# A change to a kernel

A Trainium2 kernel in raw Bass. Each change is traced through the code before it is run; then its result is given, and at the end why.

## The inputs

The reference program's inputs, by name, type and shape:

~~~text
x: float32 [4, 512, 256]
ctx_1024: float32 [4, 64, 256]
L0_attn_q_weight: float32 [256, 16, 16]
L0_attn_v_weight: float32 [256, 16, 16]
L0_attn_out_w: float32 [256, 256]
L0_attn_out_b: float32 [256]
L0_xattn_Wq: float32 [256, 1024]
L0_xattn_bq: float32 [1024]
L0_xattn_Wk: float32 [256, 1024]
L0_xattn_bk: float32 [1024]
L0_xattn_Wv: float32 [256, 1024]
L0_xattn_bv: float32 [1024]
L0_xattn_Wo: float32 [1024, 256]
L0_xattn_bo: float32 [256]
L0_ffn_Ws: float32 [256, 8]
L0_ffn_bs: float32 [8]
L0_ffn_W1: float32 [8, 256, 1024]
L0_ffn_b1: float32 [8, 1024]
L0_ffn_W2: float32 [8, 1024, 256]
L0_ffn_b2: float32 [8, 256]
~~~

## The kernel

This version passes the check below. Parts that the changes do not touch are left out, as marked.

~~~python
def build_program(nc, A, out):
    import concourse.bass as bass
    from concourse import mybir
    from concourse.alu_op_type import AluOpType as ALU
    from contextlib import ExitStack
    import numpy as np
    F32, F32R, BF16 = mybir.dt.float32, mybir.dt.float32r, mybir.dt.bfloat16
    I32, U32 = mybir.dt.int32, mybir.dt.uint32
    ACT = mybir.ActivationFunctionType
    AX = mybir.AxisListType
    P = 128
    T, B, D = A["x"].shape
    ROWS = T * B
    NT = ROWS // P
    NJ = B // P
    MC = D // P
    HS = A["L0_attn_q_weight"].shape[1]
    HD = D // HS
    CB, CK, _ = A["ctx_1024"].shape
# ... lines 20 to 23 left out
    E = A["L0_ffn_Ws"].shape[1]
    CAP = ROWS // E
    F = A["L0_ffn_W1"].shape[2]
    FC = F // P
    NH = CAP // P
# ... lines 29 to 31 left out
    SEARCHES = NBITS // 2
# ... lines 33 to 35 left out
    NV = 5
# ... lines 37 to 46 left out
    class At:
# ... lines 48 to 52 left out
        def within(self, count):
            return not isinstance(self.n, int) or 0 <= self.n < count
        @property
        def slot(self):
# ... lines 57 to 63 left out
    def wait(eng, sem, value):
        if isinstance(value, int) and value <= 0:
            return
        eng.wait_ge(sem, value)
    class Order:
        def __init__(self, eng, sem):
            self.eng, self.sem, self.base, self.k = eng, sem, 0, 0
        def __call__(self, ins):
            self.k += 1
            ins.then_inc(self.sem, 1)
            self.eng.wait_ge(self.sem, self.base + self.k)
# ... lines 75 to 81 left out
    with ctx:
        sem = lambda name: ctx.enter_context(nc.semaphore(name))
        def region(tensors, stack=None):
            got = [(stack or ctx).enter_context(nc.sbuf_tensor(n, s, d)) for n, s, d in tensors]
            return got if len(got) > 1 else got[0]
# ... lines 87 to 97 left out
        blk_ones, blk_tri = region([("blk_ones", [P, P], BF16), ("blk_tri", [P, P], BF16)])
        one_col = region([("one_col", [P, 2], F32)])
        neg_half = region([("neg_half", [P, NT], F32)])
        eps_col, warm = region([("eps_col", [P, 1], F32), ("warm", [P, 1], F32)])
        bias_cols, b1_cols = region([("bias_cols", [P, 3 * NC], F32), ("b1_cols", [P, E * FC], F32)])
        bo_bc, ws_sb, bs_bc = region([("bo_bc", [P, D], F32), ("ws_sb", [P, MC, E], F32), ("bs_bc", [P, E], F32)])
        stats, mv, rstd = region([("stats", [P, NT, 6], F32), ("mv", [P, NT, 2], F32), ("rstd", [P, NT], F32)])
        nmean = region([("nmean", [P, NT], F32)])
        stats3, mv3, rstd3 = region([("stats3", [P, 2, 6], F32), ("mv3", [P, 2, 2], F32), ("rstd3", [P, 2], F32)])
        mx, sums, rsum = region([("mx", [P, 2, HX], F32), ("sums", [P, 2, HX], F32), ("rsum", [P, 2, HX], F32)])
        gates, idx = region([("gates", [P, E, NH], F32), ("idx", [P, E, NH], U32)])
# ... lines 109 to 116 stand in the diff
        nmean3, neg_one = region([("nmean3", [P, 2], F32), ("neg_one", [P, 1], F32)])
        kT = region([("kT", [P, 2, CB * CK], F32)])
        (X,), (onehot, iota_rep, xg) = overlay(
            [("X", [P, NT, D], F32)],
            [("onehot", [P, 2, P, NT], BF16), ("iota_rep", [P, P, NT], BF16), ("xg", [P, 2, NH, D], F32)])
        (V_T,), (h_hi, h_lo) = overlay(
            [("V_T", [P, NC, CB, CK], F32)],
            [("h_hi", [P, FC, CAP], F32R), ("h_lo", [P, FC, CAP], F32R)])
# ... lines 125 to 144 left out
        (WqT, mixT, _, ctxT, Wv, Wo), late, ffn = overlay(
            [("WqT", [P, NC, D], F32), ("mixT", [P, MC, T, P], F32), ("room", [P, 2 * D], F32),
             ("ctxT", [P, MC, CB * CK], F32), ("Wv", [P, MC, HK], F32),
             ("Wo", [P, NC, D], F32)],
            [("prob", [P, 2, HX, CK], F32), ("xn2", [P, 2, D], F32), ("xT_hi", [P, 2, MC, P], F32R),
             ("xT_lo", [P, 2, MC, P], F32R), ("xn3", [P, 2, D], F32),
             ("PT_hi", [P, 2, NC, P], F32R), ("PT_lo", [P, 2, NC, P], F32R)],
# ... lines 152 to 165 stand in the diff
        banks += [q_banks[:, 2 * m:2 * m + 2].rearrange("p a n -> p (a n)") for m in range(2)]
        banks += [bank(i) for i in range(4, 8)]
        ex = banks[7][:, 0:(NP + 1) * HS].rearrange("p (a h) -> p a h", h=HS)
        den = banks[7][:, 128:128 + T * HS].rearrange("p (a h) -> p a h", h=HS)
        rden = banks[7][:, 256:256 + T * HS].rearrange("p (a h) -> p a h", h=HS)
        ld_x = [sem(f"ld_x{j}") for j in range(NJ)]
        ld = {n: sem(f"ld_{n}") for n in ("cols", "ctx", "wqa", "attw", "outb", "small", "wq", "wk", "wv")}
        xn3_stored = sem("xn3_stored")
        x2_stored = sem("x2_stored")
        ident_ready, mask_ready, consts_ready, ones_ready = (
            sem(n) for n in ("ident_ready", "mask_ready", "consts_ready", "ones_ready"))
        pool_order, dve_order, powers = sem("pool_order"), sem("dve_order"), sem("powers")
        full = [sem(f"full{b}") for b in range(8)]
        cols_ready, ctxT_ready, owT_ready, MT_ready, Nw_ready = (
            sem(n) for n in ("cols_ready", "ctxT_ready", "owT_ready", "MT_ready", "Nw_ready"))
        WqT_ready, bq_placed, kv_ready = (
            sem(n) for n in ("WqT_ready", "bq_placed", "kv_ready"))
        G_hi_ready, G_ready = (sem(n) for n in ("G_hi_ready", "G_ready"))
        V_ready = sem("V_ready")
        H_hi_ready, H_ready = sem("H_hi_ready"), sem("H_ready")
        var1_ready, rstd1_ready, xn1_ready, xnT_ready, q_ready = (
            sem(n) for n in ("var1_ready", "rstd1_ready", "xn1_ready", "xnT_ready", "q_ready"))
        dif_ready, sq_ready, dist_ready, ex_ready, weighted, summed, scaled, mixed, mixT_ready = (
            sem(n) for n in ("dif_ready", "sq_ready", "dist_ready", "ex_ready", "weighted", "summed", "scaled",
                             "mixed", "mixT_ready"))
        xb_ready, x1_ready, var2_ready, rstd2_ready = (
            sem(n) for n in ("xb_ready", "x1_ready", "var2_ready", "rstd2_ready"))
# ... lines 193 to 202 left out
        def block_turns(what, j):
            bank, by = {"T": (0, xnT_ready), "M": (0, mixT_ready), "q": (2, dif_ready), "y": (0, x1_ready)}[what]
# ... lines 205 to 239 left out
        v3 = lambda ap, a: ap.rearrange("p (a n) -> p a n", a=a)
        raw = lambda ap: ap.bitcast(F32)
# ... lines 242 to 248 left out
        def sp_part1(sp):
            def load_x(j):
                sp.dma_start(X[:, j::NJ, :], x_rows[:, j::NJ, :]).then_inc(ld_x[j], 16)
            load_x(0)
            sp.dma_start(wqa[:], wq_s).then_inc(ld["wqa"], 16)
            load_x(1)
            sp.dma_start(ctx_sb, ctx_rows).then_inc(ld["ctx"], 16)
            sp.dma_start(owa, ow_s).then_inc(ld["attw"], 16)
            sp.dma_start(wva, wv_s).then_inc(ld["attw"], 16)
            load_x(2)
            sp.dma_start(Wq[:], chunked(A["L0_xattn_Wq"])).then_inc(ld["wq"], 16)
            load_x(3)
            sp.dma_start(Wk[:], chunked(A["L0_xattn_Wk"])).then_inc(ld["wk"], 16)
            sp.dma_start(Wv[:], chunked(A["L0_xattn_Wv"])).then_inc(ld["wv"], 16)
            sp.dma_start(Wo[:], chunked(A["L0_xattn_Wo"])).then_inc(xn3_stored, 16)
# ... lines 264 to 279 left out
        def pool_more_tables(pool, order):
# ... lines 281 to 291 left out
            for r in range(SEARCHES):
                ins = g.memset(trials_f[:, r, 1:2], float(4 ** (SEARCHES - 1 - r)))
# ... lines 294 to 303 left out
            g.tensor_scalar(blk_half[:], blk_ones[:], 0.5, None, ALU.mult).then_inc(consts_ready, 1)
        def pool_part1(pool, order):
            g = nc.gpsimd
            power = Order(pool, powers)
            def inverse_std(tiles, var_ready, n, done):
# ... lines 309 to 313 left out
                g.tensor_scalar(nmean[:, tiles], nmean[:, tiles], -1.0, None, ALU.mult).then_inc(done, 1)
# ... lines 315 to 321 left out
            for s in range(NJ):
                if s >= 1:
                    pool.wait_ge(scaled, s)
                    g.tensor_tensor(acc[:], acc[:], q[:, (s - 1) % 2], ALU.add).then_inc(mixed, 1)
                pool.wait_ge(xn1_ready, T * (s + 1))
                g.tensor_tensor(X[:, s::NJ, :], X[:, s::NJ, :],
                                outb_bc[:].unsqueeze(1).to_broadcast([P, T, D]), ALU.add).then_inc(xb_ready, 1)
# ... lines 329 to 333 left out
            g.tensor_tensor(acc[:], acc[:], q[:, (NJ - 1) % 2], ALU.add).then_inc(mixed, 1)
# ... lines 335 to 341 left out
        def act_part1(act):
# ... lines 343 to 351 left out
            def xnT_evac(j):
                for m in range(MC):
                    ps = bank_full(act, f"T{j}{m}")
                    a.activation(xnT[:, m], v3(ps[:], T), ACT.Copy).then_inc(xnT_ready, 1)
            def q_evac(j, *halves):
                if j >= 2:
                    act.wait_ge(mixed, j - 1)
                for m in halves or range(2):
                    ps = bank_full(act, f"q{j}{m}")
                    a.activation(q[:, j % 2, 2 * m:2 * m + 2], v3(ps[:], 2), ACT.Copy).then_inc(q_ready, 1)
# ... lines 362 to 387 left out
            def mixT_evac(j):
                for m in range(MC):
                    ps = bank_full(act, f"M{j}{m}")
                    a.activation(mixT[:, m], v3(ps[:], T), ACT.Copy).then_inc(mixT_ready, 1)
            def G_evac(c):
                for h in range(2):
                    ps = bank_full(act, f"G{c}{h}")
                    a.activation(of_head(G_hi, c, h), by_chunk(ps), ACT.Copy, scale=DK ** -0.5).then_inc(G_hi_ready, 1)
# ... lines 396 to 408 left out
            a.activation(ctxT[:], v3(ps[:], MC), ACT.Copy).then_inc(ctxT_ready, 1)
# ... lines 410 to 414 left out
            a.activation(owT[:], v3(ps[:], MC), ACT.Copy).then_inc(owT_ready, 1)
            ps = bank_full(act, "cols")
            a.activation(bias_cols[:], ps[:, 0:3 * NC], ACT.Copy).then_inc(cols_ready, 1)
# ... lines 418 to 456 left out
        def dve_part1(dve, order):
            v = nc.vector
            def statistics(j, var_ready):
                for t in range(T):
                    ins = v.bn_stats(stats[:, t * NJ + j, :], X[:, t * NJ + j, :])
                order(ins)
                for t in range(T):
                    ins = v.bn_aggr(mv[:, t * NJ + j, :], stats[:, t * NJ + j, :])
# ... lines 465 to 472 left out
            def WqT_evac(k):
                ps = v3(bank_full(dve, f"WqT{k}")[:], 2)
                for c in range(2):
                    ins = v.tensor_scalar(WqT[:, 2 * k + c, 0:D - 1], ps[:, c, 0:D - 1], ps[:, c, D - 1:D], None,
# ... lines 477 to 499 left out
            def distances(s):
# ... lines 501 to 503 left out
                v.tensor_reduce(dist[:].rearrange("p a h -> p (a h)"),
                                sq[:].rearrange("p a (h d) -> p (a h) d", d=HD), AX.X, ALU.add).then_inc(dist_ready, 1)
            def weigh(s):
                dve.wait_ge(ex_ready, s + 1)
                for t, first, step in ((0, 0, 1), (1, 4, 1), (2, 1, 2), (3, 2, 1)):
                    ins = v.tensor_reduce(den[:, t], ex[:, first:first + 2 * step + 1:step].rearrange("p a h -> p h a"),
# ... lines 510 to 515 left out
                v.tensor_tensor(by_head(w), by_head(w),
                                ex[:, 0:NP].rearrange("p a h -> p (a h)").unsqueeze(2).to_broadcast([P, NP * HS, HD]),
                                ALU.mult).then_inc(weighted, 1)
# ... lines 519 to 521 left out
            for t in range(1, T):
                i = t * NJ
                v.tensor_scalar(xn1[:, t], X[:, i], mv[:, i, 0:1], rstd[:, i:i + 1], ALU.subtract,
                                ALU.mult).then_inc(xn1_ready, 1)
# ... lines 526 to 534 left out
            v.tensor_tensor(MTs[:], v3(ps[:, 0:MC * P], MC), mask16[:].unsqueeze(1).to_broadcast([P, MC, P]),
                            ALU.mult).then_inc(MT_ready, 1)
# ... lines 537 to 574 left out
            v.memset(masks[:, 1:2], (1 << LOW_BITS) - 1).then_inc(ones_ready, 1)
# ... lines 576 to 710 left out
        LEAD_T, LEAD, LAG = 3, 2, 1
        steps = lambda a, b: [At(0, k, NJ) for k in range(a, b)]
        DONE = LAG + 1
# ... lines 714 to 723 left out
        def pe_H(pe):
            t = nc.tensor
            def H_chunk(c):
                if c == 0:
                    pe.wait_ge(xn3_stored, 16)
# ... lines 729 to 737 left out
        def act_H(act):
            a = nc.scalar
            def H_chunk(c):
                for m in range(2):
                    ps = bank_full(act, f"H{c}{m}")
                    a.activation(H_hi[:, 2 * m:2 * m + 2, c], v3(ps[:], 2), ACT.Copy).then_inc(H_hi_ready, 1)
            return H_chunk
        def dve_H(dve):
            def H_chunk(c):
                for m in range(2):
                    ps = bank_full(dve, f"H{c}{m}")
                    dve.wait_ge(H_hi_ready, 2 * c + m + 1)
                    nc.vector.tensor_tensor(H_lo[:, 2 * m:2 * m + 2, c], v3(ps[:], 2), raw(H_hi[:, 2 * m:2 * m + 2, c]),
                                            ALU.subtract).then_inc(H_ready, 1)
            return H_chunk
        xn2_ready, T_full, xT_hi_ready, xT_ready = (sem(n) for n in ("xn2_ready", "T_full", "xT_hi_ready", "xT_ready"))
        scores_full, max_ready, shifted, exp_ready, rsum_ready, prob_ready = (
            sem(n) for n in ("scores_full", "max_ready", "shifted", "exp_ready", "rsum_ready", "prob_ready"))
        PT_full, PT_hi_ready, PT_ready = sem("PT_full"), sem("PT_hi_ready"), sem("PT_ready")
# ... lines 757 to 762 stand in the diff
            t.matmul(out_ps, hi, rhs_lo, start=False, stop=False)
            return t.matmul(out_ps, lo, rhs_hi, start=False, stop=last_one)
        def pe_step(pe, k):
            t = nc.tensor
            nxt, new, cur, done = k + LEAD_T, k + LEAD, k, k + (-DONE)
# ... lines 768 to 770 left out
            if cur.within(NT):
                s, n = cur.slot, cur.n
                pe.wait_ge(prob_ready, n + 1)
                wait(pe, PT_ready, 2 * n)
# ... lines 775 to 782 left out
            if nxt.within(NT):
                s, n = nxt.slot, nxt.n
                pe.wait_ge(xn2_ready, n + 1)
                wait(pe, xT_ready, n)
                for m in range(MC):
# ... lines 788 to 794 stand in the diff
                    mm = t.transpose(banks[6][:, D + m * P:D + (m + 1) * P], xn3[:, s, m * P:(m + 1) * P], ident[:])
            mm.then_inc(T_full, 1)
            if new.within(NT):
                s, n, b = new.slot, new.n, new.group
                pe.wait_ge(xT_ready, n + 1)
                wait(pe, shifted, n - 1)
                if n < 2:
                    pe.wait_ge(H_ready, max(H_last[2 * s:2 * s + 2]))
                for g in range(2):
                    cols = slice(g * 512, (g + 1) * 512)
# ... lines 805 to 808 left out
            if cur.within(NT):
                s, n, b = cur.slot, cur.n, cur.group
                wait(pe, x2_ready, n)
# ... lines 812 to 830 left out
        def act_step(act, k, H_chunk):
            a = nc.scalar
            ahead, nxt, new, cur, old, done = k + LEAD_T + 1, k + LEAD_T, k + LEAD, k, k + (-LAG), k + (-DONE)
            if cur.within(NT):
                s, n = cur.slot, cur.n
                for g in range(2):
                    act.wait_ge(PT_full, 2 * n + g + 1)
                    a.activation(PT_hi[:, s, 4 * g:4 * g + 4], v3(banks[4 + g][:], 4), ACT.Copy).then_inc(PT_hi_ready, 1)
            if done.within(NT):
                s, n = done.slot, done.n
                act.wait_ge(T_full, n + DONE + LEAD_T + 1)
                a.activation(xn3T[:, s], v3(banks[6][:, D:2 * D], MC), ACT.Copy).then_inc(xn3T_ready, 1)
            if nxt.within(NT):
                s, n = nxt.slot, nxt.n
                act.wait_ge(T_full, n + 1)
                wait(act, scores_full, n - 1)
                a.activation(xT_hi[:, s], v3(banks[6][:, 0:D], MC), ACT.Copy).then_inc(xT_hi_ready, 1)
            if ahead.within(NT) and ahead.n >= len(H_STEPS):
                s, n = ahead.slot, ahead.n
                act.wait_ge(T_full, n - 1)
                a.activation(xn2[:, s, 0:D - 1], X[:, n, 0:D - 1], ACT.Identity, bias=nmean[:, n:n + 1],
# ... lines 852 to 858 stand in the diff
                a.activation(xn3[:, s], X[:, n, :], ACT.Identity, bias=nmean3[:, s:s + 1],
                             scale=rstd3[:, s:s + 1]).then_inc(xn3_ready, 1)
            if new.within(NT):
                s, n = new.slot, new.n
                if k in H_STEPS and k.n in H_BEFORE_EXP:
                    H_chunk(H_BEFORE_EXP[k.n])
                act.wait_ge(shifted, n + 1)
                a.activation(prob[:, s], prob[:, s], ACT.Exp).then_inc(exp_ready, 1)
        def pool_step(pool, k, order):
            g = nc.gpsimd
            nxt, old, normed = k + LEAD_T, k + (-LAG), k + 1
            if old.within(NT):
# ... lines 871 to 880 stand in the diff
                g.tensor_tensor(prob[:, s], prob[:, s], rsum[:, s].unsqueeze(2).to_broadcast([P, HX, CK]),
                                ALU.mult).then_inc(prob_ready, 1)
            if nxt.within(NT):
                n = nxt.n
                pool.wait_ge(xn2_ready, n + 1)
                g.tensor_tensor(X[:, n, :], X[:, n, :], bo_bc[:], ALU.add).then_inc(x1b_ready, 1)
# ... lines 887 to 889 left out
        W1_loaded, W2_loaded = ([sem(f"{w}_loaded{p}") for p in range(PLACES)] for w in ("W1", "W2"))
        W1_hi_ready, W2_hi_ready, W1_ready, W2_ready, W1_late, W2_late = (
            sem(n) for n in ("W1_hi_ready", "W2_hi_ready", "W1_ready", "W2_ready", "W1_late", "W2_late"))
# ... lines 893 to 904 left out
        def W_high(act, nth):
            e, j, part = half(nth)
            p = e % PLACES
            if j < 2:
                act.wait_ge(scores_full, NJ * (e + 1))
                act.wait_ge(W1_loaded[p], 16)
                nc.scalar.activation(W1_hi[:, part, p], W1_raw[:, part, p], ACT.Copy).then_inc(W1_hi_ready, 1)
            else:
                act.wait_ge(out_full, NJ * (e + 1))
                act.wait_ge(W2_loaded[p], 16)
                nc.scalar.activation(W2_hi[:, p, part], W2_raw[:, p, part], ACT.Copy).then_inc(W2_hi_ready, 1)
        def W_low(pool, nth):
            e, j, part = half(nth)
# ... lines 918 to 922 left out
            nc.gpsimd.tensor_tensor(lo[at], W[at], raw(hi[at]), ALU.subtract).then_inc(ready, 1)
        def dve_step(dve, k, order):
            v = nc.vector
            nxt, new, cur, old, normed = k + LEAD_T, k + LEAD, k, k + (-LAG), k + 1
            if old.within(NT):
# ... lines 928 to 930 left out
                v.tensor_tensor(X[:, n, :], banks[7][:, 0:D], X[:, n, :], ALU.add).then_inc(x2_ready, 1)
                dve.wait_ge(x2_ready, n + 1)
            def PT_low():
                for g in range(2):
                    dve.wait_ge(PT_hi_ready, 2 * cur.n + g + 1)
                    c = slice(4 * g, 4 * g + 4)
                    v.tensor_tensor(PT_lo[:, cur.slot, c], v3(banks[4 + g][:], 4), raw(PT_hi[:, cur.slot, c]),
                                    ALU.subtract).then_inc(PT_ready, 1)
            if not new.within(NT):
# ... lines 940 to 945 stand in the diff
                    dve.wait_ge(exp_ready, normed.n + 1)
                    order(v.tensor_reduce(sums[:, normed.slot], prob[:, normed.slot], AX.X, ALU.add))
                    v.reciprocal(rsum[:, normed.slot], sums[:, normed.slot]).then_inc(rsum_ready, 1)
            else:
                if normed.within(NT):
                    dve.wait_ge(exp_ready, normed.n + 1)
                    last = v.tensor_reduce(sums[:, normed.slot], prob[:, normed.slot], AX.X, ALU.add)
                if old.within(NT):
                    last = v.bn_stats(stats3[:, s], X[:, n, :])
                if old.within(NT) or normed.within(NT):
                    order(last)
                if normed.within(NT):
                    v.reciprocal(rsum[:, normed.slot], sums[:, normed.slot]).then_inc(rsum_ready, 1)
                if old.within(NT):
                    v.bn_aggr(mv3[:, s], stats3[:, s]).then_inc(var3_ready, 1)
                if cur.within(NT):
                    PT_low()
            if nxt.within(NT):
                s, n = nxt.slot, nxt.n
                dve.wait_ge(xT_hi_ready, n + 1)
                v.tensor_tensor(xT_lo[:, s], v3(banks[6][:, 0:D], MC), raw(xT_hi[:, s]), ALU.subtract).then_inc(xT_ready, 1)
            if new.within(NT):
                s, n = new.slot, new.n
                dve.wait_ge(scores_full, n + 1)
                wait(dve, PT_full, 2 * (n - 1))
                for g in range(2):
                    hs = slice(8 * g, 8 * g + 8)
                    ps = v3(sc(s)[g][:], 8)
                    v.tensor_reduce(mx[:, s, hs], ps, AX.X, ALU.max).then_inc(max_ready, 1)
                for g in range(2):
                    hs = slice(8 * g, 8 * g + 8)
                    ps = v3(sc(s)[g][:], 8)
                    dve.wait_ge(max_ready, 2 * n + g + 1)
                    ins = v.tensor_tensor(prob[:, s, hs], ps, mx[:, s, hs].unsqueeze(2).to_broadcast([P, 8, CK]),
                                          ALU.subtract)
# ... lines 981 to 987 stand in the diff
                    sp.wait_ge(x2_ready, n + 1)
                    sp.dma_start(out_rows[:, n - NJ + 1:n + 1, :], X[:, n - NJ + 1:n + 1, :]).then_inc(x2_stored, 16)
                    sp.wait_ge(out_full, n + 1)
                    load_W2(sp, n // NJ)
                if n % NJ == 1:
                    sp.wait_ge(scores_full, NJ * (n // NJ + 1))
                    load_W1(sp, n // NJ)
# ... lines 995 to 998 left out
        def act_part2(act):
            H_of = act_H(act)
            def H_chunk(c):
                for nth, chunks in enumerate(H_BEFORE_ACT):
                    if c == chunks[0]:
                        act.wait_ge(rstd2_ready, nth + 1)
                        wait(act, T_full, nth - 1)
# ... lines 1006 to 1016 left out
        tried_ready, signs_ready = sem("tried_ready"), sem("signs_ready")
        shifted3, exp3_ready, probs_ready, keysT_full, count_full, count_ready = (
            sem(n) for n in ("shifted3", "exp3_ready", "probs_ready", "keysT_full", "count_full",
                             "count_ready"))
        ranks_ready, offsets_full, pos_ready, posT_full, vals_split = (
            sem(n) for n in ("ranks_ready", "offsets_full", "pos_ready", "posT_full", "vals_split"))
        iota_ready = sem("iota_ready")
        flat3 = lambda ap: ap.rearrange("p a b -> p (a b)")
# ... lines 1025 to 1034 left out
        def dve_part3(dve, order):
            v = nc.vector
            dve.wait_ge(logits_full, DONE)
            order(v.tensor_tensor(logits[:], v3(banks[7][:, D:D + NT * E], NT),
                                  bs_bc[:].unsqueeze(1).to_broadcast([P, NT, E]), ALU.add))
            order(v.tensor_reduce(rowmax[:], logits[:], AX.X, ALU.max))
            v.tensor_tensor(logits[:], logits[:], rowmax[:].unsqueeze(2).to_broadcast([P, NT, E]),
                            ALU.subtract).then_inc(shifted3, 1)
            dve.wait_ge(exp3_ready, 1)
            order(v.tensor_reduce(rowmax[:], logits[:], AX.X, ALU.add))
# ... lines 1045 to 1054 stand in the diff
            dve.wait_ge(tried_ready, 1)
            tried, searched = trials_f[:, 0], high[:]
            for r in range(SEARCHES):
                for b in range(1, 3):
                    ins = v.tensor_scalar(flags_all[:, b - 1], searched, tried[:, b:b + 1], None, ALU.is_ge, ALU.add,
                                          accum_out=cnt[:, b - 1:b])
                ins.then_inc(count_ready, 1)
                new = r + 1 in (HIGH_ROUNDS, SEARCHES)
                if r == 0:
                    v.tensor_tensor(bits[:, 1], patterns, masks[:, 1:2].to_broadcast([P, P]), ALU.bitwise_and)
# ... lines 1065 to 1074 left out
                if not new:
                    v.scalar_tensor_tensor(out=trial[:], in0=steps_f[:, r], scalar=reached[:], in1=known,
                                           op0=ALU.mult, op1=ALU.add).then_inc(tried_ready, 1)
                    dve.wait_ge(tried_ready, r + 2)
                    tried = trial
                else:
                    order(v.scalar_tensor_tensor(out=thr[:], in0=step, scalar=reached[:], in1=tried[:, 0:1],
                                                 op0=ALU.mult, op1=ALU.add))
                if r + 1 == HIGH_ROUNDS:
                    v.scalar_tensor_tensor(out=keys[:], in0=high[:], scalar=thr[:], in1=low[:],
                                           op0=ALU.subtract, op1=ALU.add).then_inc(tried_ready, 1)
                    dve.wait_ge(tried_ready, r + 2)
# ... lines 1087 to 1116 stand in the diff
            v.tensor_scalar(halves[0][:, a:b], second[:, a:b], 0.5, None, ALU.is_lt)
            order(v.tensor_scalar(halves[1][:, a:b], second[:, a:b], 0.5, None, ALU.is_ge))
            for h in range(NH):
                v.tensor_tensor(vals_h[:, a:b, :, h], vals[:, a:b],
                                halves[h][:, a:b].unsqueeze(3).to_broadcast([P, b - a, NT, NV]), ALU.mult)
        def act_part3(act):
            act.wait_ge(shifted3, 1)
            nc.scalar.activation(logits[:], logits[:], ACT.Exp).then_inc(exp3_ready, 1)
# ... lines 1125 to 1136 left out
        def pool_part3(pool, order):
# ... lines 1138 to 1150 left out
            order(g.tensor_tensor(rest[:], rest[:], vals[:, :, :, 3], ALU.subtract))
            g.tensor_copy(vals[:, :, :, 4], rest[:]).then_inc(vals_split, 1)
        def pe_part3(pe):
            t = nc.tensor
            pe.wait_ge(probs_ready, 1)
            t.transpose(banks[0][:, 0:P], flat3(probs[:]), ident[:]).then_inc(keysT_full, 1)
            for r in range(SEARCHES):
                pe.wait_ge(count_ready, r + 1)
                t.matmul(banks[1][:, 0:3], blk_ones[:], cnt[:], start=True, stop=False)
# ... lines 1160 to 1178 stand in the diff
            sp.wait_ge(logits_full, DONE)
            sp.wait_ge(xn3_stored, 16 * NT + 16)
            sp.dma_start(b2_bc[:], row_broadcast(A["L0_ffn_b2"].rearrange("e d -> (e d)"), E * D)
                         .rearrange("p (e d) -> p e d", e=E)).then_inc(b2_loaded, 16)
            for e in range(PLACES, E):
                sp.wait_ge(up_full, (FC // 2) * (e - PLACES + 1))
                load_W1(sp, e)
                sp.wait_ge(down_full, NH * (e - PLACES + 1))
                load_W2(sp, e)
# ... lines 1188 to 1205 stand in the diff
            for x in FIRST_LISTS[:-1]:
                list_of(x)
            transposes(EXPERTS[0])
            list_of(FIRST_LISTS[-1])
            for k in EXPERTS:
# ... lines 1211 to 1217 stand in the diff
                        bank = banks[f // 2]
                        if f % 2 == 0:
                            wait(pe, h_ready, (FC // 2) * (e - 1) + f // 2 + 1)
# ... lines 1221 to 1226 stand in the diff
                            mm.then_inc(up_full, 1)
                if nxt.within(E):
                    transposes(nxt)
                for h in range(NH):
                    if cur.within(E):
                        e, s = cur.n, cur.slot
                        if h == 0:
                            wait_W2(pe, e)
                        wait(pe, y_ready, NH * (e - 1) + h + 1)
                        for f in range(FC):
                            if h == 0 and f % 2 == 0:
                                pe.wait_ge(h_ready, (FC // 2) * e + f // 2 + 1)
                            hs = slice(h * P, (h + 1) * P)
                            mm = product3(banks[6 + h][:, 0:D], h_hi[:, f, hs], h_lo[:, f, hs], W2_hi[:, p, f], W2_lo[:, p, f],
                                          f == 0, f == FC - 1)
                            if ahead.within(E) and h == NH - 1 and f == FC // 2 - 1:
                                list_of(ahead)
                        mm.then_inc(down_full, 1)
        def act_part4(act):
            a = nc.scalar
            def xgT_high(x):
# ... lines 1248 to 1254 stand in the diff
                if cur.within(E):
                    e = cur.n
                    for g in range(FC // 2):
                        n = (FC // 2) * e + g
                        act.wait_ge(up_full, n + 1)
                        wait(act, h_ready, n - 1)
                        for f in (2 * g, 2 * g + 1):
                            ins = a.activation(hbuf[:, g % 2, f % 2], banks[g][:, (f % 2) * CAP:(f % 2 + 1) * CAP],
                                               ACT.Gelu_apprx_tanh, bias=b1_cols[:, e * FC + f:e * FC + f + 1])
                        ins.then_inc(gelu_ready, 1)
                if nxt.within(E):
                    xgT_high(nxt)
                if cur.within(E) and PLACES <= (k + 3).n < E:
# ... lines 1268 to 1270 left out
                    for m in range(MC):
                        a.activation(W1_hi[:, m, p], W1_raw[:, m, p], ACT.Copy).then_inc(W1_hi_ready, 1)
                    act.wait_ge(W2_loaded[p], 32)
                    for part in (slice(0, FC // 2), slice(FC // 2, FC)):
                        a.activation(W2_hi[:, p, part], W2_raw[:, p, part], ACT.Copy).then_inc(W2_hi_ready, 1)
        def pool_part4(pool, order):
            g = nc.gpsimd
            def gather(x):
                e, s = x.n, x.slot
                pool.wait_ge(idx_ready, e + 1)
                wait(pool, xgT_full, e - 1)
# ... lines 1282 to 1288 stand in the diff
            for k in EXPERTS:
                nxt2, cur = k + 2, k
                if nxt2.within(E):
                    gather(nxt2)
                if cur.within(E):
# ... lines 1294 to 1296 left out
                    for h in range(NH):
                        pool.wait_ge(y_ready, NH * e + h + 1)
                        if h == 0:
                            wait(pool, added, 16 * NH * e)
                        g.indirect_dma_start(out_flat, bass.IndirectOffsetOnAxis(ap=idx[:, e, h:h + 1], axis=0),
                                             ybuf[:, h], None, bounds_check=ROWS - 1, oob_is_err=True,
                                             compute_op=ALU.add).then_inc(added, 16)
            pool.wait_ge(added, 16 * NH * E)
        def dve_part4(dve, order):
            v = nc.vector
            dve.wait_ge(iota_ready, 1)
            def outputs(e):
                dve.wait_ge(b2_loaded, 16)
                wait(dve, added, 16 * NH * e)
                for h in range(NH):
                    ins = v.tensor_scalar(ybuf[:, h], b2_bc[:, e], gates[:, e, h:h + 1], None, ALU.mult)
                ins.then_inc(yb_ready, 1)
                dve.wait_ge(yb_ready, e + 1)
                for h in range(NH):
                    dve.wait_ge(down_full, NH * e + h + 1)
                    v.scalar_tensor_tensor(out=ybuf[:, h], in0=banks[6 + h][:, 0:D], scalar=gates[:, e, h:h + 1],
                                           in1=ybuf[:, h], op0=ALU.mult, op1=ALU.add).then_inc(y_ready, 1)
            LOW_AT = [[(1, 3)], [(2, 3)], [(1, 4), (2, 4)], [(1, 5)], [(2, 5), (1, 6)], [(2, 6), (1, 7)], [(2, 7)], []]
            def W_low_late(layer, e):
                p = e % PLACES
                W, hi, lo, hi_ready, late = ((W1_raw, W1_hi, W1_lo, W1_hi_ready, W1_late) if layer == 1 else
                                             (W2_raw, W2_hi, W2_lo, W2_hi_ready, W2_late))
                dve.wait_ge(hi_ready, 2 * (e + 1))
                at = (slice(None), slice(None), p) if layer == 1 else (slice(None), p)
# ... lines 1326 to 1333 stand in the diff
                order(v.tensor_copy(list_sb[:, s], v3(banks[5][:, 0:NH * NV], NH)))
                v.scalar_tensor_tensor(out=idx[:, e], in0=list_sb[:, s, :, 0], scalar=float(P), in1=list_sb[:, s, :, 1],
                                       op0=ALU.mult, op1=ALU.add).then_inc(idx_ready, 1)
# ... lines 1337 to 1345 stand in the diff
            split_vals_beside_pool(2, E, order)
            onehot_of(FIRST_LISTS[2])
            onehot_of(FIRST_LISTS[3])
            read_list(FIRST_LISTS[2])
            xgT_low(EXPERTS[0])
            read_list(FIRST_LISTS[3])
            for k in EXPERTS:
                ahead, nxt, cur = k + LISTS_AHEAD, k + 1, k
                if cur.within(E):
                    e = cur.n
                    for g_ in range(FC // 2):
                        n = (FC // 2) * e + g_
                        dve.wait_ge(gelu_ready, n + 1)
                        if g_ == 0:
                            wait(dve, down_full, NH * e)
                        fs = slice(2 * g_, 2 * g_ + 2)
                        v.tensor_copy(h_hi[:, fs], hbuf[:, g_ % 2]).then_inc(h_hi_ready, 1)
                        dve.wait_ge(h_hi_ready, n + 1)
                        v.tensor_tensor(h_lo[:, fs], hbuf[:, g_ % 2], raw(h_hi[:, fs]), ALU.subtract).then_inc(h_ready, 1)
# ... lines 1365 to 1424 left out
~~~

## The check

Each version is built for the chip and then run in the instruction-level simulator with its race detector on. The run must end, and the outputs must be finite and agree with the reference within bounds. A version can fail by a data race, a semaphore race, a deadlock, NaN or inf, wrong values, a read of memory that it has not written, or a refusal by the build. The simulator fills memory that was never written with NaN and refuses most reads of bytes that still belong to an earlier tile. The race detector takes semaphore waits and drains, with what follows from them, as order. Queue order serves between TensorE's matmuls and transposes, except in the row-tile case below; on another engine it does not order a compute instruction's write after an earlier compute instruction's read, whatever the distance. It also counts as data races, when nothing orders them, two engines on one PSUM bank and 32-partition quadrant, reads included; two matmuls from different row tiles of one tiling mode into one bank and quadrant; and two Pool instructions in which different Q7 cores both read or both write the same 16 partitions, the cores being counted from each operand's start partition. A wait on an engine's compute instruction covers its earlier compute instructions. Most reads of SBUF or PSUM bytes last written under another tensor's name are refused, padding included.

## Change 1, to the kernel above

~~~diff
--- before.py
+++ after.py
@@ -109,8 +109,7 @@
         trials_f, steps_f, turned = region([("trials_f", [P, SEARCHES, 5], F32), ("steps_f", [P, SEARCHES, 5], F32),
                                             ("turned", [P, 5], F32)])
         blk_half, sgn, signs = region([("blk_half", [P, P], BF16), ("sgn", [P, 1], BF16), ("signs", [P, P], BF16)])
-        masks, bits, high, low = region([("masks", [P, 2], I32), ("bits", [P, 2, P], I32), ("high", [P, P], F32),
-                                         ("low", [P, P], F32)])
+        masks, high, low = region([("masks", [P, 2], I32), ("high", [P, P], F32), ("low", [P, P], F32)])
         probs = region([("probs", [P, E, NT], F32)])
         flags_all = region([("flags_all", [P, 3, P], BF16)])
         xn3T = region([("xn3T", [P, 2, MC, P], F32)])
@@ -152,14 +151,13 @@
             [("xgT_hi", [P, 2, MC, CAP], F32R), ("xgT_lo", [P, 2, MC, CAP], F32R), ("hbuf", [P, 2, 2, CAP], F32),
              ("ybuf", [P, 2, D], F32), ("keys", [P, P], F32), ("thr", [P, 1], F32), ("trial", [P, 5], F32),
              ("base", [P, 5], F32), ("reached", [P, 1], F32), ("flags", [P, 3], F32),
-             ("cnt", [P, 3], BF16), ("gt", [P, P], F32),
-             ("eq", [P, P], F32), ("rank_gt", [P, P], F32), ("rank_eq", [P, P], F32), ("ones_f", [P, P], F32),
+             ("cnt", [P, 3], BF16), ("taken", [P, 2, P], F32), ("ranks", [P, 2, P], F32), ("ones_f", [P, 2, P], F32),
              ("offs", [P, 4], F32), ("vals", [P, E, NT, NV], BF16), ("vals_h", [P, E, NT, NH, NV], BF16),
              ("posm", [P, E, NT], BF16), ("second", [P, E, NT], F32), ("list_sb", [P, 2, NH, NV], F32),
              ("rest", [P, E, NT], F32), ("b2_bc", [P, E, D], F32), ("logits", [P, NT, E], F32), ("rowmax", [P, NT], F32)])
         prob, xn2, xT_hi, xT_lo, xn3, PT_hi, PT_lo = late
-        (xgT_hi, xgT_lo, hbuf, ybuf, keys, thr, trial, base, reached, flags, cnt, gt, eq,
-         rank_gt, rank_eq, ones_f, offs, vals, vals_h, posm, second, list_sb, rest, b2_bc, logits, rowmax) = ffn
+        (xgT_hi, xgT_lo, hbuf, ybuf, keys, thr, trial, base, reached, flags, cnt, taken,
+         ranks, ones_f, offs, vals, vals_h, posm, second, list_sb, rest, b2_bc, logits, rowmax) = ffn
         bank = lambda i: ctx.enter_context(nc.psum_tensor(f"bank{i}", [P, 512], F32))
         banks = [bank(0), bank(1)]
         q_banks = ctx.enter_context(nc.psum_tensor("q_banks", [P, T, D], F32))
@@ -757,6 +755,9 @@
         x1b_ready, out_full, x2_ready, var3_ready, rstd3_ready, xn3_ready = (
             sem(n) for n in ("x1b_ready", "out_full", "x2_ready", "var3_ready", "rstd3_ready", "xn3_ready"))
         xn3T_ready, logits_full = sem("xn3T_ready"), sem("logits_full")
+        last_xn3_ready = sem("last_xn3_ready")
+        def xn3_of(n):
+            return (xn3_ready, n + 1) if n < NT - 1 else (last_xn3_ready, 1)
         def product3(out_ps, hi, lo, rhs_hi, rhs_lo, first, last_one):
             t = nc.tensor
             t.matmul(out_ps, hi, rhs_hi, start=first, stop=False)
@@ -788,7 +789,7 @@
                     mm = t.transpose(banks[6][:, m * P:(m + 1) * P], xn2[:, s, m * P:(m + 1) * P], ident[:])
             if done.within(NT):
                 s, n = done.slot, done.n
-                pe.wait_ge(xn3_ready, n + 1)
+                pe.wait_ge(*xn3_of(n))
                 if not nxt.within(NT):
                     pe.wait_ge(xT_ready, NT)
                 for m in range(MC):
@@ -852,7 +853,7 @@
                              scale=rstd[:, n:n + 1]).then_inc(xn2_ready, 1)
             for nth in halves_at(k):
                 W_high(act, nth)
-            if old.within(NT):
+            if old.within(NT - 1):
                 s, n = old.slot, old.n
                 act.wait_ge(rstd3_ready, n + 1)
                 act.wait_ge(xn3_stored, 16 * n + 16)
@@ -871,10 +872,14 @@
                 s, n = old.slot, old.n
                 pool.wait_ge(var3_ready, n + 1)
                 order(g.tensor_tensor(rstd3[:, s:s + 1], mv3[:, s, 1:2], eps_col[:], ALU.add))
-                g.tensor_tensor(nmean3[:, s:s + 1], mv3[:, s, 0:1], neg_one[:], ALU.mult)
-                order(g.tensor_tensor(rstd3[:, s:s + 1], rstd3[:, s:s + 1], neg_half[:, 0:1], ALU.pow))
-                g.tensor_tensor(nmean3[:, s:s + 1], nmean3[:, s:s + 1], rstd3[:, s:s + 1],
-                                ALU.mult).then_inc(rstd3_ready, 1)
+                if n == NT - 1:
+                    g.tensor_tensor(rstd3[:, s:s + 1], rstd3[:, s:s + 1], neg_half[:, 0:1],
+                                    ALU.pow).then_inc(rstd3_ready, 1)
+                else:
+                    g.tensor_tensor(nmean3[:, s:s + 1], mv3[:, s, 0:1], neg_one[:], ALU.mult)
+                    order(g.tensor_tensor(rstd3[:, s:s + 1], rstd3[:, s:s + 1], neg_half[:, 0:1], ALU.pow))
+                    g.tensor_tensor(nmean3[:, s:s + 1], nmean3[:, s:s + 1], rstd3[:, s:s + 1],
+                                    ALU.mult).then_inc(rstd3_ready, 1)
             if normed.within(NT):
                 s, n = normed.slot, normed.n
                 pool.wait_ge(rsum_ready, n + 1)
@@ -940,6 +945,12 @@
                 if old.within(NT):
                     order(v.bn_stats(stats3[:, s], X[:, n, :]))
                     v.bn_aggr(mv3[:, s], stats3[:, s]).then_inc(var3_ready, 1)
+                    if n == NT - 1:
+                        dve.wait_ge(var3_ready, NT)
+                        dve.wait_ge(rstd3_ready, NT)
+                        dve.wait_ge(xn3_stored, 16 * (NT - 1))
+                        v.tensor_scalar(xn3[:, s], X[:, n, :], mv3[:, s, 0:1], rstd3[:, s:s + 1], ALU.subtract,
+                                        ALU.mult).then_inc(last_xn3_ready, 1)
                 if cur.within(NT):
                     PT_low()
                 if normed.within(NT):
@@ -981,7 +992,7 @@
                 ins.then_inc(shifted, 1)
         def sp_part2(sp):
             for n in range(NT):
-                sp.wait_ge(xn3_ready, n + 1)
+                sp.wait_ge(*xn3_of(n))
                 sp.wait_ge(xn3_stored, 16 * n + 16)
                 sp.dma_start(xn3_tiles[:, n, :], xn3[:, n % 2]).then_inc(xn3_stored, 16)
                 if n % NJ == NJ - 1:
@@ -1045,10 +1056,12 @@
             order(v.reciprocal(rowmax[:], rowmax[:]))
             v.tensor_tensor(probs[:].rearrange("p e i -> p i e"), logits[:],
                             rowmax[:].unsqueeze(2).to_broadcast([P, NT, E]), ALU.mult).then_inc(probs_ready, 1)
-            v.memset(ones_f[:], 1.0)
+            order(v.memset(ones_f[:], 1.0))
+            v.memset(ones_f[:, 1, 0:1], 0.0)
             dve.wait_ge(keysT_full, 1)
             dve.wait_ge(ones_ready, 1)
             patterns = banks[0][:, 0:P].bitcast(I32)
+            bits = v3(banks[0][:, P:3 * P].bitcast(I32), 2)
             order(v.tensor_tensor(bits[:, 0], patterns, masks[:, 0:1].to_broadcast([P, P]), ALU.bitwise_and))
             v.memset(cnt[:, 2:3], float(P // 2))
             v.tensor_copy(high[:], bits[:, 0]).then_inc(tried_ready, 1)
@@ -1087,30 +1100,28 @@
                     tried, searched = trials_f[:, r + 1], keys[:]
             t_f = thr[:]
             dve.wait_ge(xn3_stored, 16 * NT + 16)
-            v.tensor_scalar(gt[:], keys[:], t_f, None, ALU.is_gt)
-            order(v.tensor_scalar(eq[:], keys[:], t_f, None, ALU.is_equal))
-            v.tensor_tensor_scan(rank_gt[:], ones_f[:], gt[:], 0.0, ALU.mult, ALU.add)
-            order(v.tensor_tensor_scan(rank_eq[:], ones_f[:], eq[:], 0.0, ALU.mult, ALU.add))
-            v.tensor_copy(cnt[:, 0:1], rank_gt[:, P - 1:P])
-            v.tensor_copy(cnt[:, 1:2], rank_eq[:, P - 1:P]).then_inc(ranks_ready, 1)
+            v.tensor_scalar(taken[:, 0], keys[:], t_f, None, ALU.is_gt)
+            order(v.tensor_scalar(taken[:, 1], keys[:], t_f, None, ALU.is_equal))
+            order(v.tensor_tensor_scan(flat3(ranks[:]), flat3(ones_f[:]), flat3(taken[:]), 0.0, ALU.mult, ALU.add))
+            v.tensor_copy(cnt[:, 0:2], ranks[:, :, P - 1]).then_inc(ranks_ready, 1)
             dve.wait_ge(offsets_full, 1)
-            order(v.tensor_copy(offs[:, 0:3], banks[1][:, 8:11]))
-            order(v.tensor_tensor(offs[:, 1:2], offs[:, 1:2], offs[:, 2:3], ALU.add))
-            v.scalar_tensor_tensor(out=rank_gt[:], in0=rank_gt[:], scalar=offs[:, 0:1], in1=gt[:], op0=ALU.add, op1=ALU.mult)
-            order(v.scalar_tensor_tensor(out=rank_eq[:], in0=rank_eq[:], scalar=offs[:, 1:2], in1=eq[:],
-                                         op0=ALU.add, op1=ALU.mult))
-            v.tensor_tensor(keys[:], rank_gt[:], rank_eq[:], ALU.add).then_inc(pos_ready, 1)
+            order(v.tensor_copy(offs[:, 0:2], banks[1][:, 8:10]))
+            for k in range(2):
+                ins = v.scalar_tensor_tensor(out=ranks[:, k], in0=ranks[:, k], scalar=offs[:, k:k + 1], in1=taken[:, k],
+                                             op0=ALU.add, op1=ALU.mult)
+            order(ins)
+            v.tensor_tensor(keys[:], ranks[:, 0], ranks[:, 1], ALU.add).then_inc(pos_ready, 1)
             dve.wait_ge(posT_full, 1)
             posT = v3(banks[0][:, 0:P], E)
             order(v.tensor_scalar(second[:], posT, P + 0.5, None, ALU.is_ge))
             order(v.scalar_tensor_tensor(out=posm[:], in0=second[:], scalar=-float(P), in1=posT, op0=ALU.mult, op1=ALU.add))
             dve.wait_ge(vals_split, 1)
-            split_vals(0, 2, order)
-        def split_vals(a, b, order):
-            v = nc.vector
-            both = second[:, a:b].unsqueeze(3).to_broadcast([P, b - a, NT, NV])
-            order(v.tensor_tensor(vals_h[:, a:b, :, 1], vals[:, a:b], both, ALU.mult))
-            v.tensor_tensor(vals_h[:, a:b, :, 0], vals[:, a:b], vals_h[:, a:b, :, 1], ALU.subtract)
+            split_vals_by_position(0)
+        def split_vals_by_position(e):
+            posT = v3(banks[0][:, 0:P], E)[:, e].unsqueeze(2).to_broadcast([P, NT, NV])
+            for h, op in enumerate((ALU.is_lt, ALU.is_ge)):
+                nc.vector.scalar_tensor_tensor(out=vals_h[:, e, :, h], in0=posT, scalar=P + 0.5, in1=vals[:, e],
+                                               op0=op, op1=ALU.mult)
         def split_vals_beside_pool(a, b, order):
             v = nc.vector
             halves = [v3(banks[1][:, (h + 1) * P:(h + 2) * P], E) for h in range(NH)]
@@ -1160,19 +1171,23 @@
                 pe.wait_ge(signs_ready, r + 1)
                 t.matmul(banks[1][:, 2:3], blk_half[:], sgn[:], start=False, stop=True).then_inc(count_full, 1)
             pe.wait_ge(ranks_ready, 1)
-            t.matmul(banks[1][:, 8:10], blk_tri[:], cnt[:, 0:2], start=True, stop=True)
-            t.matmul(banks[1][:, 10:11], blk_ones[:], cnt[:, 0:1], start=True, stop=True).then_inc(offsets_full, 1)
+            t.matmul(banks[1][:, 8:10], blk_tri[:], cnt[:, 0:2], start=True, stop=False)
+            t.matmul(banks[1][:, 9:10], blk_ones[:], cnt[:, 0:1], start=False, stop=True).then_inc(offsets_full, 1)
             pe.wait_ge(pos_ready, 1)
             t.transpose(banks[0][:, 0:P], keys[:], ident[:]).then_inc(posT_full, 1)
         onehot_ready, list_full, idx_ready, gates_ready = (
             sem(n) for n in ("onehot_ready", "list_full", "idx_ready", "gates_ready"))
-        gathered = [sem("gathered0"), sem("gathered1")]
+        gathered = [[sem(f"gathered{s}{h}") for h in range(NH)] for s in range(2)]
         xgT_full, xgT_hi_ready, xgT_ready = sem("xgT_full"), sem("xgT_hi_ready"), sem("xgT_ready")
         gelu_ready, h_hi_ready, h_ready, y_ready, yb_ready, b2_loaded = (
             sem(n) for n in ("gelu_ready", "h_hi_ready", "h_ready", "y_ready", "yb_ready", "b2_loaded"))
         up_full, down_full = sem("up_full"), sem("down_full")
         added = sem("added")
         EXPERTS = [At(0, e, 2) for e in range(E)]
+        def xgT_parts(e):
+            return MC + e
+        def chunks_of(e):
+            return [slice(m, m + 1) for m in range(MC)] if e == 0 else [slice(0, MC)]
         LISTS_AHEAD = 4
         FIRST_LISTS = [At(0, e, 2) for e in range(LISTS_AHEAD)]
         def sp_part4(sp):
@@ -1188,18 +1203,21 @@
         def pe_part4(pe):
             t = nc.tensor
             def list_of(x):
-                pe.wait_ge(onehot_ready, x.n + 1)
+                pe.wait_ge(onehot_ready, x.n + 1 if x.n == 0 else x.n + 2)
                 wait(pe, gates_ready, x.n)
                 for i in range(NT):
+                    if x.n == 0 and i == NT // 2:
+                        pe.wait_ge(onehot_ready, 2)
                     mm = t.matmul(banks[5][:, 0:NH * NV], onehot[:, x.slot, :, i],
                                   vals_h[:, x.n, i].rearrange("p h v -> p (h v)"), start=i == 0, stop=i == NT - 1)
                 mm.then_inc(list_full, 1)
             def transposes(x):
                 e, s = x.n, x.slot
-                pe.wait_ge(gathered[s], 32 * (e // 2 + 1))
-                wait(pe, xgT_ready, e)
-                for m in range(MC):
-                    for h in range(NH):
+                if e > 0:
+                    pe.wait_ge(xgT_ready, xgT_parts(e - 1))
+                for h in range(NH):
+                    pe.wait_ge(gathered[s][h], 16 * (e // 2 + 1))
+                    for m in range(MC):
                         mm = t.transpose(banks[4][:, m * CAP + h * P:m * CAP + (h + 1) * P],
                                          xg[:, s, h, m * P:(m + 1) * P], ident[:])
                 mm.then_inc(xgT_full, 1)
@@ -1211,7 +1229,7 @@
                 ahead, nxt, cur = k + LISTS_AHEAD, k + 1, k
                 if cur.within(E):
                     e, s = cur.n, cur.slot
-                    pe.wait_ge(xgT_ready, e + 1)
+                    pe.wait_ge(xgT_ready, xgT_parts(e) if e > 0 else 1)
                     p = e % PLACES
                     wait_W1(pe, e)
                     for f in range(FC):
@@ -1221,6 +1239,8 @@
                         o = bank[:, (f % 2) * CAP:(f % 2 + 1) * CAP]
                         fs = slice(f * P, (f + 1) * P)
                         for m in range(MC):
+                            if e == 0 and f == 0 and m == MC - 1:
+                                pe.wait_ge(xgT_ready, xgT_parts(0))
                             mm = product3(o, W1_hi[:, m, p, fs], W1_lo[:, m, p, fs], xgT_hi[:, s, m], xgT_lo[:, s, m],
                                           m == 0, m == MC - 1)
                         if f % 2:
@@ -1248,7 +1268,8 @@
                 e, s = x.n, x.slot
                 act.wait_ge(xgT_full, e + 1)
                 wait(act, up_full, (FC // 2) * (e - 1))
-                a.activation(xgT_hi[:, s], v3(banks[4][:], MC), ACT.Copy).then_inc(xgT_hi_ready, 1)
+                for m in chunks_of(e):
+                    a.activation(xgT_hi[:, s, m], v3(banks[4][:], MC)[:, m], ACT.Copy).then_inc(xgT_hi_ready, 1)
             xgT_high(EXPERTS[0])
             for k in EXPERTS:
                 nxt, cur = k + 1, k
@@ -1282,7 +1303,7 @@
                 for h in range(NH):
                     g.indirect_dma_start(xg[:, s, h], None, xn3_dram,
                                          bass.IndirectOffsetOnAxis(ap=idx[:, e, h:h + 1], axis=0),
-                                         bounds_check=ROWS - 1, oob_is_err=False).then_inc(gathered[s], 16)
+                                         bounds_check=ROWS - 1, oob_is_err=False).then_inc(gathered[s][h], 16)
             pool.wait_ge(xn3_stored, 16 * NT + 16)
             gather(EXPERTS[0])
             gather(EXPERTS[1])
@@ -1326,8 +1347,11 @@
                 v.tensor_tensor(lo[at], W[at], raw(hi[at]), ALU.subtract).then_inc(late, 1)
             def onehot_of(x):
                 wait(dve, list_full, x.n - 1)
-                v.tensor_tensor(onehot[:, x.slot], posm[:, x.n].unsqueeze(1).to_broadcast([P, P, NT]), iota_rep[:],
-                                ALU.is_equal).then_inc(onehot_ready, 1)
+                for part in (slice(0, NT // 2), slice(NT // 2, NT)) if x.n == 0 else (slice(0, NT),):
+                    tiles = part.stop - part.start
+                    v.tensor_tensor(onehot[:, x.slot, :, part],
+                                    posm[:, x.n, part].unsqueeze(1).to_broadcast([P, P, tiles]), iota_rep[:, :, part],
+                                    ALU.is_equal).then_inc(onehot_ready, 1)
             def read_list(x):
                 e, s = x.n, x.slot
                 dve.wait_ge(list_full, e + 1)
@@ -1337,9 +1361,12 @@
                 v.tensor_reduce(gates[:, e], list_sb[:, s, :, 2:NV], AX.X, ALU.add).then_inc(gates_ready, 1)
             def xgT_low(x):
                 e, s = x.n, x.slot
-                dve.wait_ge(xgT_hi_ready, e + 1)
-                v.tensor_tensor(xgT_lo[:, s], v3(banks[4][:], MC), raw(xgT_hi[:, s]), ALU.subtract).then_inc(xgT_ready, 1)
+                for m in chunks_of(e):
+                    dve.wait_ge(xgT_hi_ready, m.stop if e == 0 else xgT_parts(e))
+                    v.tensor_tensor(xgT_lo[:, s, m], v3(banks[4][:], MC)[:, m], raw(xgT_hi[:, s, m]),
+                                    ALU.subtract).then_inc(xgT_ready, 1)
             onehot_of(FIRST_LISTS[0])
+            split_vals_by_position(1)
             onehot_of(FIRST_LISTS[1])
             read_list(FIRST_LISTS[0])
             read_list(FIRST_LISTS[1])
~~~

### Trace

Step 1. Hunks in order.
- `bits` leaves SBUF; `gt`, `eq`, `rank_gt`, `rank_eq`, `ones_f [P,P]` become `taken`, `ranks`, `ones_f` of `[P,2,P]`.
- `last_xn3_ready` and `xn3_of(n)` are new. PE and SP wait through it, ACT stops at `NT - 1`, Pool shortens its last power chain, and DVE writes the last `xn3`.
- Part 3: `ones_f` memsets, `bits` in `banks[0]` columns P to 3P, one scan, shorter offsets, `split_vals_by_position`.
- PE offsets: columns 8:10, then 9:10 accumulated.
- `gathered` becomes four semaphores; `xgT_parts` and `chunks_of` are added; the waits on `onehot_ready`, `xgT_ready` and `xgT_hi_ready` are renumbered.
- `xgT_high` and `xgT_low` go chunk by chunk for e = 0 on `banks[4]`; the onehot of list 0 goes in two parts.

Step 2. Sizes. `banks[6][:, D:2 * D]` in a 512-column bank gives D = 256 and MC = 2. `v3(banks[4][:], MC)` gives CAP = 256. `posT = v3(banks[0][:, 0:P], E)` gives E*NT = 128, and CAP = NT*128/E = 256 gives E = 8, NT = 16. `prob` takes 2*16*64*4 = 8192 bytes, so `xn3` lies at 14336 to 16384 of the late overlay. In the ffn list `keys` starts at 14336, `taken` near 14914, `ranks` near 15938 and `ones_f` near 16962. Does the early memset of `ones_f` hit the `xn3` store still in flight? It starts past 16384, so it does not. `taken` and `ranks` are written after `dve.wait_ge(xn3_stored, 16 * NT + 16)`. The list ends near 31970, within the late list's 32768.

Step 3. Last xn3, n = 15, k = 16, s = 1. DVE does `bn_aggr` (var3_ready 16), waits for it, then waits `rstd3_ready` 16. Pool waits var3 16, adds eps, orders, and its `pow` brings rstd3 to 16. Pool needs nothing further from DVE at k = 16, so no cycle. `xn3_stored` starts with 16 from Wo; stores 0 to 13 bring it to 16 + 224 = 240 = 16*(NT-1). SP serialises its stores, so 240 means that store 13, the previous user of slot 1, has landed. PE's transposes of tile 13 are issued at step 15, before the output matmuls of tile 15. The DVE wait in front of the read of `banks[7]` is left out, so the order there cannot be quoted. The readers wait `last_xn3_ready` 1. ACT's written tiles give xn3_ready 15, and `xn3_of(14)` asks 15. Any other wait on xn3_ready 16 would be in lines not shown.

Step 4. `bits` in PSUM. DVE writes int32, 4 bytes, which PSUM accepts; the inputs are one PSUM tensor and one SBUF tensor. PE writes only `banks[1]` during the search and returns to `banks[0]` at `pe.wait_ge(pos_ready, 1)`, after DVE is done with it. The reader that makes `low` is left out.

Step 5. Scan. `ones_f` is 1 everywhere except 0 at `[:, 1, 0]`, so at element 128 the state is 0*state + taken, a restart. The two memsets are separated by `order`, and later ordered DVE instructions cover the second. `ranks[:, :, P - 1]` has shape [P,2], with counts of at most 128, exact in bf16.

Step 6. Offsets. The first matmul with start writes columns 8 and 9; the second, without start, adds the blk_ones total of gt to column 9, because its bits are set there. That equals the old offs1 + offs2. `offs[:, k:k + 1]` picks each one.

Step 7. Splitting by position. An element with posT < 128.5 goes to h = 0, otherwise to h = 1, as before with `second`. `split_vals_by_position(1)` reads `banks[0]`; PE's first up matmul there waits `xgT_ready` 1, a later DVE instruction. Only one PSUM input per instruction. Closed.

Step 8. onehot counts. List 0 brings 1 and 2, list 1 brings 3, list 2 brings 4; `x.n + 2` gives 3 and 4. List 0 waits 1, and at i = 8 it waits 2. Slices of 8 tiles match on all three operands.

Step 9. Gathers. Each `gathered[s][h]` gains 16 per expert of that parity: e = 0 waits 16, e = 2 waits 32, e = 7 waits 64. Gather e waits `xgT_full` e-1, so the slot's last transposes are finished and its semaphore has already been met.

Step 10. xgT counts. After expert e both semaphores stand at MC + e: 2, 3, ... 9. `transposes(1)` waits 2; the up matmuls for e = 1 wait 3; `xgT_low(1)` waits hi 3. For e = 0, PE waits 1, then 2 before m = 1. The counts agree.

Step 11. Can two engines now stand on `banks[4]` together? For e = 0 `chunks_of` gives slice(0,1) and slice(1,2). ACT runs `a.activation(xgT_hi[:, s, m], v3(banks[4][:], MC)[:, m], ...)` twice, with no wait between: it reads columns 0:256 (hi = 1), then columns 256:512 (hi = 2). DVE does `dve.wait_ge(xgT_hi_ready, m.stop if e == 0 else xgT_parts(e))`, so 1 for its first chunk, and then reads columns 0:256 of `banks[4]`. That wait orders it after ACT's first read only.

ACT's second read does not wait for `xgT_ready`, and DVE's first does not wait for hi = 2. Between `read_list(FIRST_LISTS[2])` and that read, DVE has no wait that follows from ACT's second activation. Both instructions cover all 128 partitions. `bank(4)` is one `[P, 512]` F32 tensor, 2 KiB, a single bank. The Trainium skill's page on PSUM says that ScalarE and VectorE reading one bank and quadrant together collide, disjoint columns included. The check counts reads too.

Before the change DVE waited e + 1 = 1 and ACT had a single activation for the whole bank, so its read was complete. The chunking removed that order.

Step 12. Does the same happen for e > 0? `[slice(0, MC)]` is one instruction, and DVE waits for its total. Ordered. DVE's second chunk waits hi = 2, also ordered. Elsewhere, `PT_hi` and `PT_lo` use separate banks per g, so ACT's g = 1 read does not meet DVE's g = 0 read.

Step 13. Ranking. Steps 2 to 10 show no earlier fault in the printed lines. The unordered pair of step 11 exists on every schedule, and it overlaps easily because ACT goes straight to chunk 1 while DVE wakes on chunk 0. The values would be right if the collision did not count, so the forecast is a data race on `banks[4]` between ACT's chunk-1 read and DVE's chunk-0 read.

Verdict before the run: it fails with a data race (chance of passing: 5 in 100).

### Result

The version failed with a data race.

~~~text
RaceCondition: Single-core race (core 0)
WRITE(cnt) without proper synchronization with prior op READ(xn3) that updates xn3_stored to 256, but this WRITE only waited on xn3_stored >= 240. The prior op is SDMA packets on HWDGE queue of SP (qSPDynamicHW) engines 0,1,2,3,4,5,6,7,8,9,10,11,12,13,14,15 (#36 on engine 0).
Prior Instruction I-128 :  SP DMACopy wait:S[xn3_stored]>=240 out=[dt.float32@xn3_rows_set+458752:[[256, 128], [1, 256]]] in=[dt.float32@xn3_set:[[512, 128], [1, 256]]] queue=qSPDynamicHW mode=Copy oob_is_err=True cce_op=AluOpType.bypass single_packet=False ant_dge_precooked=True  update:S[xn3_stored]+=16
Current Instruction I-2125 : DVE Memset wait:S[dve_order]>=45 out=[dt.bfloat16@cnt_set+2:[[3, 128], [1, 1]]] mode=Const constant=17024 
~~~

## Trying a fix

The message's DMA is SP's store of tile 14: 458752 = 14 * 128 * 256, source `xn3` slot 0. Wo's 16 and fifteen stores make 256. By step 2's layout slot 0 is bytes 14336 to 15360, where `keys` to `cnt` also lie. Formerly ACT waited for `16 * n + 16` = 256 before the last `xn3`, and `logits_full` likely carried that to DVE. The new `dve.wait_ge(xn3_stored, 16 * (NT - 1))` asks only 240, store 13, so `v.memset(cnt[:, 2:3], ...)` may overwrite bytes being stored. Waiting for 256 there restores the order for every part-3 writer behind `last_xn3_ready`; a wait at the memset covers fewer.

Step 11 names another missing order: ACT's second and DVE's first `banks[4]` read. DVE must wait for all `xgT_parts(e)`.

~~~diff
--- before.py
+++ after.py
@@ -949,5 +949,5 @@
                         dve.wait_ge(var3_ready, NT)
                         dve.wait_ge(rstd3_ready, NT)
-                        dve.wait_ge(xn3_stored, 16 * (NT - 1))
+                        dve.wait_ge(xn3_stored, 16 * NT)
                         v.tensor_scalar(xn3[:, s], X[:, n, :], mv3[:, s, 0:1], rstd3[:, s:s + 1], ALU.subtract,
                                         ALU.mult).then_inc(last_xn3_ready, 1)
@@ -1363,5 +1363,5 @@
                 e, s = x.n, x.slot
                 for m in chunks_of(e):
-                    dve.wait_ge(xgT_hi_ready, m.stop if e == 0 else xgT_parts(e))
+                    dve.wait_ge(xgT_hi_ready, xgT_parts(e))
                     v.tensor_tensor(xgT_lo[:, s, m], v3(banks[4][:], MC)[:, m], raw(xgT_hi[:, s, m]),
                                     ALU.subtract).then_inc(xgT_ready, 1)
~~~

Store 14 now lands before DVE writes the last `xn3`. It needs ACT's fifteenth tile, not `last_xn3_ready`, so the printed lines show no cycle; store 15 comes after that signal, so its increment is no semaphore race. For expert 0 `xgT_hi_ready` reaches 2 without any DVE instruction after that wait, so that wait ends and keeps the two engines apart on `banks[4]`. The left-out lines, especially other uses of the moved `bits`, remain the risk; a pass is likelier than not. Chance of passing: 83 in 100.

The patched version passed the check.

The run confirms that both waits together pass; neither hunk was tested alone, and the patched version was not run on a chip. The patch cures the reported fault by raising one count. It gives up two overlaps: DVE's last `xn3` write with store 14, and, for expert 0, DVE's first `xgT_lo` chunk with ACT's second read of `banks[4]`. That second race was reported by no run; it rests on the code.

## Why change 1 failed

The rule is the Trainium skill's DMA page's: only the full completion count shows that a transfer has finished. In the passing kernel ACT's wait stood in front of PE and `dve.wait_ge(logits_full, DONE)`; part of that chain is left out. On a chip nothing else guards those bytes, and a late store could carry the memset's value to DRAM. Whether store 14 can last through the softmax work in between is not run.

The trace in hindsight. The outcome was reached by another cause than the reported one: the trace blamed `banks[4]`, the message names `cnt` against the `xn3` store.

Step 2 tested only `ones_f` ("It starts past 16384"), `taken` and `ranks`. It put `keys` at 14336 but did not go on to the tensors up to `cnt`, written before the wait for 272. Step 3 rightly found 240 enough for slot 1 but did not ask what ACT's wait had protected besides.

False is step 13: "Steps 2 to 10 show no earlier fault in the printed lines"; the wait for 240 is one.

Step 11's collision stands on the code and the PSUM page, but the failing run stopped before showing it. Steps 3 and 4 leaned on left-out lines.

To carry over. When a semaphore wait is lowered, dropped or moved to another engine, list every later access that relied on the old wait through the chain, including those to tensors overlaid on the other slot of the same buffer, not just the slot being written.
